# A change to a kernel

A Trainium2 kernel in raw Bass. Each change is traced through the code before it is run; then its result is given, and at the end why.

## The inputs

From the reference program:

~~~python
kernel_name = 'mk_decoder_postln_d1_seqx_r8_f05ee3'
~~~

The reference program's inputs, by name, type and shape:

~~~text
x: float32 [8, 128, 256]
ctx_2048: float32 [8, 128, 256]
L0_attn_ln_g: float32 [256]
L0_attn_ln_b: float32 [256]
L0_attn_Wq: float32 [256, 256]
L0_attn_bq: float32 [256]
L0_attn_Wk: float32 [256, 256]
L0_attn_bk: float32 [256]
L0_attn_Wv: float32 [256, 256]
L0_attn_bv: float32 [256]
L0_attn_Wo: float32 [256, 256]
L0_attn_bo: float32 [256]
L0_xattn_ssm_kernel: float32 [16, 256]
L0_xattn_D: float32 [16]
L0_ffn_W_q: float32 [256, 128]
L0_ffn_keys: float32 [2, 64, 64]
L0_ffn_down_embed: float32 [512, 256]
L0_ffn_up_embed: float32 [512, 256]
L0_ffn_gate_w: float32 [256, 1024]
L0_ffn_up_w: float32 [256, 1024]
L0_ffn_down_w: float32 [1024, 256]
~~~

## The kernel

This version passes the check below. Parts that the changes do not touch are left out, as marked.

~~~python
import concourse.bass as bass
from concourse import mybir
from contextlib import ExitStack
import numpy as np
def decoder_layer(nc, x, ctx_in, wq, wk, wv, wo, taps, w_query, keys, down_embed, up_embed, gate_w, up_w, down_w,
                  cols, rows, out):
    fp32 = mybir.dt.float32
    f32r = mybir.dt.float32r
    bf16 = mybir.dt.bfloat16
    i32 = mybir.dt.int32
    u32 = mybir.dt.uint32
    ALU = mybir.AluOpType
    ACT = mybir.ActivationFunctionType
    AX = mybir.AxisListType
    P = 128
    B, S, D = x.shape
    KC = D // P
    H = 16
# ... lines 19 to 21 left out
    RG = 4
    EPS = 1e-5
    MASKED = -1e30
    ND = HD // 2 + 1
    WR = ND - 2
    YW = HD + WR
    KW = HD + ND - 1
    NPR = ND * HD
    F = gate_w.shape[1]
    FM = F // P
    NE = down_embed.shape[0]
    EC = NE // P
    NK = keys.shape[2]
    TK = 8
    NT = B
    G = 2
    TG = NT // G
    LOWEST = -3.0e38
# ... lines 40 to 42 left out
    with es:
# ... lines 44 to 48 left out
        def sem(name):
            return es.enter_context(nc.semaphore(name))
        def over(ap, at, shape, dt=fp32):
            step = [1]
            for m in reversed(shape[2:]):
                step.insert(0, step[0] * m)
            v = bass.AP(ap.tensor, ap.offset + at, [list(ap.ap[0])] + [[a, m] for a, m in zip(step, shape[1:])])
            assert at + step[0] * shape[1] <= int(np.prod(ap.shape[1:]))
            return v if dt == fp32 else v.bitcast(dt)
        def at(name, home, off, shape, dt=fp32):
            return nc.alloc_sbuf_tensor_at(name, shape, dt, offset=where[home] + 4 * off)
        x_sb = sb("x_sb", [P, B, D])
# ... lines 61 to 69 left out
        key_sb = sb("key_sb", [P, 2, NK])
        gate_sb = sb("gate_sb", [P, KC, F])
        up_sb = sb("up_sb", [P, KC, F])
        down_sb = sb("down_sb", [P, FM, D])
        de_sb = sb("de_sb", [P, EC, D])
        ue_sb = sb("ue_sb", [P, EC, D])
        ident = sb("ident", [P, P])
# ... lines 77 to 94 left out
        avT = sb("avT", [P, KC, P])
# ... lines 96 to 106 left out
        Y = sb("Y", [P, KC, H, B, ND, YW])
        pT = sb("pT", [P, RG, KC, 2, P])
        kv = sb("kv", [P, 2, KC, 2, B, ND, HD])
        x1 = sb("x1", [P, B, D])
        kk = sb("kk", [P, KC, H, B, KW])
        QW = WR + HD + ND - 1
        qq = at("qq", "kT", 0, [P, 2, KC, H, QW])
        z = [over(pT[:, :, :, :, :], 0, [P, KC, TK, H, HD]),
             over(kv[:, :, :, :, :, :, :], 0, [P, KC, TK, H, HD])]
        res2 = at("res2", "kT", 960, [P, 2, D])
# ... lines 117 to 120 left out
        x2 = xb_sb
        x2T = at("x2T", "av", 96, [P, 2, KC, P])
        x2T_hi = at("x2T_hi", "c_sb", 0, [P, KC, B, P], f32r)
# ... lines 124 to 140 stand in the diff
        cnt = sb("cnt", [P, NT, TK])
        cx = sb("cx", [P, NT, TK])
        rk = over(qm_home, 0, [P, 2, TK, NK])
# ... lines 144 to 153 stand in the diff
        deT_lo = at("deT_lo", "kT", 1536, [P, KC, NE], f32r)
        W1 = KC * F
        gate_hi = at("gate_hi", "toep", 0, [P, KC, F], f32r)
        gate_lo = at("gate_lo", "toep", W1, [P, KC, F], f32r)
        up_hi = at("up_hi", "gate_sb", 0, [P, KC, F], f32r)
        up_lo = at("up_lo", "xh", 0, [P, KC, F], f32r)
        down_hi = at("down_hi", "up_sb", 0, [P, FM, D], f32r)
        down_lo = at("down_lo", "kk", 0, [P, FM, D], f32r)
        ue_hi = at("ue_hi", "down_sb", 0, [P, EC, D], f32r)
        ue_lo = at("ue_lo", "down_sb", EC * D, [P, EC, D], f32r)
        es_t = at("es_t", "toep", 0, [P, 2, NE])
        cT_hi = at("cT_hi", "toep", 1024, [P, 2, EC, P], f32r)
        cT_lo = at("cT_lo", "toep", 2048, [P, 2, EC, P], f32r)
        y_out = at("y_out", "toep", 3072, [P, 2, D])
        res4 = at("res4", "toep", 3584, [P, 2, D])
# ... lines 169 to 172 left out
        ps = es.enter_context(nc.psum_tensor("ps", [P, 8, 512], fp32))
        sc_ps = ps[:, 0:RG, :]
        xT_ps = ps[:, 4, 0:D].rearrange("p (c t) -> p c t", c=KC)
        K_ps = xT_ps
        Q_ps = ps[:, 5, 0:D].rearrange("p (c t) -> p c t", c=KC)
        V_ps = ps[:, 5, D:2 * D]
        PV_ps = ps[:, 6, 0:H * (DH + 1)].rearrange("p (h e) -> p h e", h=H)
        avT_ps = ps[:, 6, 0:D].rearrange("p (c t) -> p c t", c=KC)
        wo_ps = ps[:, 6, 0:D]
        CW = B * NPR
        conv_ps = ps[:, 7, 0:CW]
        names = """qkb_r crev_r l_x0 l_x1 l_cols l_rows l_toep0 l_toep1 l_toep2 l_toep3 l_ctx l_wq l_wk l_wv l_wo l_wqr l_key l_gate
        l_up l_down l_de l_ue consts id_r pool_o dve_o ones xb mv1_r var1_r rstd1_r ctxT kk_r toep_r kv_r conv_mm conv_ev y_r
# ... lines 186 to 196 stand in the diff
        def bc(ap, axis, n):
            a = ap.unsqueeze(axis)
            shape = list(a.shape)
# ... lines 200 to 203 left out
        def _(sp):
# ... lines 205 to 220 left out
            for e in range(2):
                sp.dma_start(key_sb[64 * e:64 * e + 64, :, :], keys.rearrange("t d k -> d t k")
                             ).then_inc(s["l_key"], 16)
# ... lines 224 to 231 left out
        def _(pool):
            n = [0]
            def link(ins):
                n[0] += 1
                ins.then_inc(s["pool_o"], 1)
                pool.wait_ge(s["pool_o"], n[0])
            nc.gpsimd.memset(ones_bf[:, :], 1.0).then_inc(s["consts"], 1)
# ... lines 239 to 248 left out
            nc.gpsimd.affine_select(out=mask_qk[:, :], in_=zeros_bf[:, :], compare_op=ALU.is_ge, fill=MASKED,
                                    base=0, pattern=[[-1, P]], channel_multiplier=1).then_inc(s["consts"], 1)
            pool.wait_ge(s["id_r"], 1)
            nc.gpsimd.tensor_copy(ident_bf[:, :], ident[:, :]).then_inc(s["consts"], 1)
# ... lines 253 to 256 left out
            for b in range(B):
                for r in range(RG):
                    pool.wait_ge(s["max_r"], RG * b + r + 1)
# ... lines 260 to 275 left out
                for r in range(RG):
                    pool.wait_ge(s["p_r"], RG * b + r + 1)
# ... lines 278 to 281 left out
                if b == 0:
# ... lines 283 to 288 left out
                    nc.gpsimd.iota(iota_i[:, :], pattern=[[1, NK]], base=0, channel_multiplier=0).then_inc(s["pool_o"], 1)
                    n[0] += 1
                    pool.wait_ge(s["pool_o"], n[0])
                    nc.gpsimd.tensor_copy(iota_f[:, :], iota_i[:, :]).then_inc(s["consts"], 1)
                pool.wait_ge(s["conv_ev"], 2 * KC * (b + 1))
                for c in range(KC):
                    yv = Y[:, c, 2 * b:2 * b + 2, :, 1:1 + WR, :].rearrange("p h b d i -> p (h b) d i")
                    nc.gpsimd.tensor_copy(yv[:, :, :, 0:WR], yv[:, :, :, HD:YW]).then_inc(s["y_r"], 1)
            pool.wait_ge(s["xh_r"], B)
            nc.gpsimd.memset(qm, 0.0).then_inc(s["qm0"], 1)
            attn_rstd(B - 1)
            for c in range(KC):
                pool.wait_ge(s["deT_r"], 2 * (c + 1))
                nc.gpsimd.tensor_tensor(deT_lo[:, c, :], deT[:, c, :], deT_hi[:, c, :], ALU.subtract
                                        ).then_inc(s["deT_lo_r"], 1)
            def wide_low(i):
                pool.wait_ge(s["wide_hi_r"], i + 1)
                w, hi, lo = wide[i]
                nc.gpsimd.tensor_tensor(lo, w, hi, ALU.subtract).then_inc(s["wide_lo_r"], 1)
            def x2_low(b):
                pool.wait_ge(s["x2Ts_r"], 2 * (b + 1))
# ... lines 310 to 326 stand in the diff
                    nc.gpsimd.tensor_scalar(rk[:, t % 2, k, :], iota_f[:, :], f8[:, t, 1, k:k + 1], float(TK - k),
                                            ALU.is_equal, ALU.mult).then_inc(s["rk_r"], 1)
            def rank_and_count(t):
                pool.wait_ge(s["rank_r"], t + 1)
                if t == 0:
                    pool.wait_ge(s["cx_r"], 1)
                nc.gpsimd.tensor_tensor(pd[:, t, :, :], bc(rank[:, t, :], 1, TK), bc(cx[:, t, :], 2, NK), ALU.add
                                        ).then_inc(s["pd1_r"], 1)
            def weigh(t):
                pool.wait_ge(s["pd2_r"], t + 1)
                if t == 0:
                    pool.wait_ge(s["exz_r"], 1)
                nc.gpsimd.tensor_tensor(pd[:, t, :, :], pd[:, t, :, :], bc(ex[:, t, :], 2, NK), ALU.mult
                                        ).then_inc(s["pd3_r"], 1)
# ... lines 341 to 359 stand in the diff
                    last_rstd(t - 1)
            last_rstd(NT - 1)
        @blk.scalar
        def _(act):
# ... lines 364 to 381 left out
            def rounded_cols(b):
# ... lines 383 to 386 left out
                nc.scalar.copy(kT_bf[:, :, :], kT[:, b % 2, :, :]).then_inc(s["qkb_r"], 1)
                nc.scalar.copy(qT_bf[:, :, :, :].rearrange("p c e t -> p (c e t)"),
                               qT[:, b % 2, :, :, :].rearrange("p c e t -> p (c e t)")).then_inc(s["qkb_r"], 1)
            def probs(b, r):
                act.wait_ge(s["st_r"], 2 * b + r // 2 + 1)
                if b >= 1:
                    act.wait_ge(s["pv_r"], RG * (b - 1) + r + 1)
                nc.scalar.activation(pT[:, r, :, :, :].rearrange("p t e q -> p (t e q)"), sc_ps[:, r, :], ACT.Exp
                                     ).then_inc(s["p_r"], 1)
# ... lines 396 to 403 left out
            nc.scalar.copy(x1[:, :, :], view(c_sb[:, :, :], [[D, B], [-1, D]], D - 1)).then_inc(s["crev_r"], 1)
            norm_cols(1)
            for b in range(B):
                act.wait_ge(s["ctxT"], b + 1)
                nc.scalar.copy(kk[:, :, :, b, 0:HD], ps[:, 6 + b % 2, 0:D].rearrange("p (c h i) -> p c h i", c=KC, h=H)
                               ).then_inc(s["kk_r"], 1)
            for b in range(B):
                if b >= 1:
                    conv_out(2 * b, 0)
                    act.wait_ge(s["avT_r"], b)
                    nc.scalar.copy(avT[:, :, :], avT_ps).then_inc(s["avTs_r"], 1)
# ... lines 415 to 418 left out
                for r in range(RG):
# ... lines 420 to 422 left out
                conv_out(2 * b, 1)
                conv_out(2 * b + 1, 0)
# ... lines 425 to 436 stand in the diff
                    act.wait_ge(s["z_r"], 2 * KC * (b - 1))
                src = ps[:, 2 + b % 2, 0:D].rearrange("p (c h i) -> p (c h) i", c=KC, h=H)
                dst = qq[:, b % 2, :, :, :].rearrange("p c h i -> p (c h) i")
                nc.scalar.copy(dst[:, :, WR:WR + HD], src).then_inc(s["qq_r"], 1)
                nc.scalar.copy(dst[:, :, WR + HD:QW], src[:, :, 0:ND - 1]).then_inc(s["qq_r"], 1)
                nc.scalar.copy(dst[:, :, 0:WR], src[:, :, HD - WR:HD]).then_inc(s["qq_r"], 1)
            def x2_cols(b):
                act.wait_ge(s["x2T_r"], b + 1)
                if b >= 2:
                    act.wait_ge(s["qp_r"], b - 1)
                    act.wait_ge(s["x2T_lo_r"], b - 1)
                src = ps[:, 6, 0:D].rearrange("p (c t) -> p c t", c=KC)
                nc.scalar.copy(x2T[:, b % 2, :, :], src).then_inc(s["x2Ts_r"], 1)
                nc.scalar.copy(x2T_hi[:, :, b, :], src).then_inc(s["x2Ts_r"], 1)
            def wide_high(i):
# ... lines 452 to 461 stand in the diff
                act.wait_ge(s["qp_r"], b + 1)
                if b == 0:
                    act.wait_ge(s["qm0"], 1)
                cols = qm[:, 2 * P * b:2 * P * (b + 1)].rearrange("p (t e) -> p t e", e=2)
# ... lines 466 to 479 stand in the diff
                    route_cols(b - 2)
# ... lines 481 to 487 stand in the diff
                g, m = divmod(u, FM)
                nc.scalar.copy(hT_hi[:, m, 512 * g:512 * (g + 1)], gs[:, u % 3, :]).then_inc(s["h_hi_r"], 1)
            gate_silu(0)
            x2_cols(B - 1)
            route_cols(B - 2)
# ... lines 493 to 510 stand in the diff
                                         ew[:, :, :, :].rearrange("p t a b -> p (t a b)"), ACT.Exp
                                         ).then_inc(s["ex_r"], 1)
                    nc.scalar.activation(ex[:, :, :], ex[:, :, :], ACT.Exp).then_inc(s["ex_r"], 1)
                    nc.scalar.activation(ey[:, :, :], ey[:, :, :], ACT.Exp).then_inc(s["ex_r"], 1)
            def gate_expert(t):
                act.wait_ge(s["ed_r"], t + 1)
                if t >= 2:
# ... lines 518 to 542 stand in the diff
                link(V.bn_stats(stat1[:, b, :], x_sb[:, b, :]))
                V.bn_aggr(mv1[:, b, :], stat1[:, b, :]).then_inc(s["mv1_r"], 1)
            def xhat(b):
                if b >= 2:
                    dve.wait_ge(s["xT_r"], b - 1)
                V.tensor_scalar(xh[:, b % 2, :], x_sb[:, b, :], mv1[:, b, 0:1], rstd1[:, b:b + 1], ALU.subtract,
                                ALU.mult).then_inc(s["xh_r"], 1)
            def kv_products(b):
                if b >= 2:
                    dve.wait_ge(s["conv_mm"], 2 * KC * (b - 1))
                for c in range(KC):
                    src = kk[:, c, 2 * b:2 * b + 2, :, 0:HD]
                    V.tensor_tensor(kv[:, b % 2, c, :, :, :, :].rearrange("p h b d i -> p (h b) d i"),
                                    view(src, [[KW, 2 * B], [0, ND], [1, HD]]),
                                    view(src, [[KW, 2 * B], [1, ND], [1, HD]]), ALU.mult).then_inc(s["kv_r"], 1)
            def q_cols(b):
# ... lines 559 to 561 left out
                for c in range(KC):
                    for e in range(2):
                        V.tensor_scalar(qT[:, b % 2, c, e, :], Q_ps[:, c, :], bq_col[:, c:c + 1],
                                        head_sel[:, e:e + 1], ALU.add, ALU.mult).then_inc(s["q_r"], 1)
            def v_rows(b):
                dve.wait_ge(s["v_r"], b + 1)
                if b >= 2:
                    dve.wait_ge(s["pv_r"], RG * (b - 1))
                V.tensor_tensor(vext[:, b % 2, :, 0:DH], V_ps.rearrange("p (h e) -> p h e", h=H),
                                bv_row[:, :].rearrange("p (h e) -> p h e", h=H), ALU.add).then_inc(s["vv_r"], 1)
            def row_max(b, r):
                if r == 0:
                    dve.wait_ge(s["sc_r"], b + 1)
                if b >= 1:
                    dve.wait_ge(s["shift_r"], RG * (b - 1) + r + 1)
# ... lines 577 to 579 left out
            def attn_norm(b):
                dve.wait_ge(s["pv_r"], RG * (b + 1))
                link(V.reciprocal(rsum[:, :], PV_ps[:, :, DH]))
                if b >= 1:
                    dve.wait_ge(s["avT_r"], b)
                V.tensor_tensor(av[:, :].rearrange("p (h e) -> p h e", h=H), PV_ps[:, :, 0:DH],
                                bc(rsum[:, :], 2, DH), ALU.mult).then_inc(s["av_r"], 1)
            def attn_res(b):
                dve.wait_ge(s["wo_r"], b + 1)
                if b == 0:
                    dve.wait_ge(s["xb"], 1)
                V.tensor_tensor(res[:, :], wo_ps, xb_sb[:, b, :], ALU.add).then_inc(s["res_r"], 1)
                dve.wait_ge(s["res_r"], b + 1)
                link(V.bn_stats(stat2[:, :], res[:, :]))
                link(V.bn_aggr(mv2[:, :], stat2[:, :]))
                V.tensor_scalar(var2[:, :], mv2[:, 1:2], EPS, None, ALU.add).then_inc(s["var2_r"], 1)
            def attn_out(b):
                dve.wait_ge(s["rstd2_r"], b + 1)
                V.tensor_scalar(x1[:, b, :], res[:, :], mv2[:, 0:1], rstd2[:, :], ALU.subtract, ALU.mult
                                ).then_inc(s["x1_r"], 1)
            def skip_weights(g):
                dve.wait_ge(s[f"l_toep{g}"], 16)
                for h in range(4 * g, 4 * g + 4):
                    V.scalar_tensor_tensor(toep[:, h, 0:P], anti[:, :], skip_row[:, h:h + 1], toep[:, h, 0:P],
                                           ALU.mult, ALU.add).then_inc(s["toep_r"], 1)
            def variances(b0, b1):
# ... lines 606 to 608 left out
                V.tensor_scalar(var1[:, b0:b1], mv1[:, b0:b1, 1], EPS, None, ALU.add).then_inc(s["var1_r"], 1)
# ... lines 610 to 624 left out
            for b in range(B):
# ... lines 626 to 642 left out
                if b >= 1:
                    attn_res(b - 1)
                if b + 1 < B:
                    q_cols(b + 1)
                if b >= 1:
                    attn_out(b - 1)
                if b + 1 < B:
                    v_rows(b + 1)
                if b + 2 < B:
# ... lines 652 to 660 stand in the diff
                    if b == 0:
                        dve.wait_ge(s["y_r"], KC * B)
                    if b >= 2:
                        dve.wait_ge(s["red_r"], b - 1)
                row = B * ND * YW
                yb = Y[:, c, :, b, :, :]
                q0 = qq[:, b % 2, c, :, :]
                V.tensor_tensor(z[b % 2][:, c, 0:ND, :, :], view(yb, [[YW, ND], [row, H], [1, HD]], WR),
                                view(q0, [[1, ND], [QW, H], [1, HD]], WR), ALU.mult).then_inc(s["z_r"], 1)
                V.tensor_tensor(z[b % 2][:, c, ND:TK, :, :], view(yb, [[YW - 1, WR], [row, H], [1, HD]], YW + WR - 1),
                                view(q0, [[-1, WR], [QW, H], [1, HD]], WR - 1), ALU.mult).then_inc(s["z_r"], 1)
            def cross_res(b):
                dve.wait_ge(s["red_r"], b + 1)
                r = res2[:, b % 2, :]
                link(V.tensor_tensor(r, ps[:, 4 + b % 2, 0:D], x1[:, b, :], ALU.add))
                link(V.bn_stats(stat3[:, :], r))
                link(V.bn_aggr(mv3[:, :], stat3[:, :]))
                V.tensor_scalar(var3[:, :], mv3[:, 1:2], EPS, None, ALU.add).then_inc(s["var3_r"], 1)
            def cross_out(b):
# ... lines 680 to 688 stand in the diff
                    cross_products(b + 2, 0)
                cross_out(b)
                if b + 2 < B:
                    cross_products(b + 2, 1)
            def hidden(u):
# ... lines 694 to 725 stand in the diff
                            ALU.subtract).then_inc(s["ein_r"], 1)
            V.tensor_tensor(ex[:, :, :], rt[:, :, 0, 0:TK], bc(v8[:, :, 0, 0], 2, TK), ALU.subtract
                            ).then_inc(s["ein_r"], 1)
            V.tensor_tensor(ey[:, :, :], rt[:, :, 1, :], bc(v8[:, :, 1, 0], 2, NK), ALU.subtract
                            ).then_inc(s["ein_r"], 1)
            link(V.tensor_tensor(sel[:, :, :, :], pair_r[:, :, :, :], pair[:, :, :, :], ALU.not_equal))
            link(V.tensor_reduce(cnt[:, :, :], sel[:, :, :, :], AX.X, ALU.add))
            hidden(10)
            link(V.tensor_tensor(tmp[:, :, :, :], bc(f8[:, :, 0, :], 2, TK),
                                 view(iota_f[:, 0:TK], [[0, NT], [1, TK], [0, TK]]), ALU.is_equal))
            link(V.tensor_tensor(tmp[:, :, :, :], tmp[:, :, :, :], bc(cnt[:, :, :], 2, TK), ALU.mult))
# ... lines 737 to 745 stand in the diff
            link(V.tensor_tensor(tmp[:, :, :, :], bc(fx64[:, :, :], 3, TK), bc(f8[:, :, 1, :], 2, TK), ALU.add))
            fl = "p t a b -> p (t a b)"
            link(V.scalar_tensor_tensor(tmp[:, :, :, :].rearrange(fl), tmp[:, :, :, :].rearrange(fl), float(NE - 1),
                                        ew[:, :, :, :].rearrange(fl), ALU.is_ge, ALU.mult))
            link(V.tensor_reduce(p511[:, :], tmp[:, :, :, :], AX.XY, ALU.add))
# ... lines 751 to 764 stand in the diff
                                       ALU.is_gt, ALU.mult).then_inc(s["pd2_r"], 1)
            def combine(t):
                dve.wait_ge(s["pd3_r"], t + 1)
                link(V.tensor_copy(pd[:, t, TK - 1, NK - 1:NK], p511[:, t:t + 1]))
# ... lines 769 to 783 stand in the diff
                link(V.tensor_tensor(r, ps[:, t % 2, 0:D], x2[:, t, :], ALU.add))
                link(V.bn_stats(stat4[:, :], r))
                link(V.bn_aggr(mv4[:, :], stat4[:, :]))
                V.tensor_scalar(var4[:, :], mv4[:, 1:2], EPS, None, ALU.add).then_inc(s["var4_r"], 1)
# ... lines 788 to 790 left out
                V.tensor_scalar(y_out[:, t % 2, :], r, mv4[:, 0:1], rstd4[:, :], ALU.subtract, ALU.mult
                                ).then_inc(s["yo_r"], 1)
            def combined_low(t):
                dve.wait_ge(s["cTs_r"], t + 1)
# ... lines 795 to 811 stand in the diff
        @blk.tensor
        def _(pe):
            M = nc.tensor.matmul
            T = nc.tensor.transpose
            def x_transpose(b):
# ... lines 817 to 819 left out
                for c in range(KC):
                    last = T(xT_ps[:, c, :], xh[:, b % 2, c * P:(c + 1) * P], ident[:, :])
# ... lines 822 to 848 left out
            def scores(b):
                pe.wait_ge(s["qkb_r"], 2 * (b + 1))
                if b >= 1:
                    pe.wait_ge(s["p_r"], RG * b)
# ... lines 853 to 862 left out
            def scores_t(b, half):
                pe.wait_ge(s["shift_r"], RG * b + 2 * half + 2)
# ... lines 865 to 874 left out
            def values(b, r):
                pe.wait_ge(s["pm_r"], RG * b + r + 1)
# ... lines 877 to 886 left out
            def out_project(b):
                pe.wait_ge(s["av_r"], b + 1)
                if b == 0:
                    pe.wait_ge(s["l_wo"], 16)
                for c in range(KC):
                    last = T(avT_ps[:, c, :], av[:, c * P:(c + 1) * P], ident[:, :])
                last.then_inc(s["avT_r"], 1)
            def out_project2(b):
                pe.wait_ge(s["avTs_r"], b + 1)
                for c in range(KC):
                    last = M(wo_ps, avT[:, c, :], w_sb["o"][:, c, :], start=(c == 0), stop=(c == KC - 1))
                last.then_inc(s["wo_r"], 1)
# ... lines 899 to 923 left out
            pe.wait_ge(s["consts"], 1)
# ... lines 925 to 930 left out
            pe.wait_ge(s["consts"], 3)
            for b in range(B):
# ... lines 933 to 938 left out
                else:
# ... lines 940 to 943 left out
                    out_project2(b - 1)
# ... lines 945 to 957 left out
                if b + 1 < B:
                    project_values(b + 1)
# ... lines 960 to 973 stand in the diff
                    pe.wait_ge(s["qq_r"], 3 * (b - 1))
                for c in range(KC):
                    last = T(ps[:, 2 + b % 2, c * P:(c + 1) * P], x1[:, b, c * P:(c + 1) * P], ident[:, :])
                last.then_inc(s["x1T_r"], 1)
            def cross_sum(b):
# ... lines 979 to 981 left out
                for c in range(KC):
                    for t in range(TK):
                        last = M(ps[:, 4 + b % 2, c * P:(c + 1) * P], z[b % 2][:, c, t, :, :].rearrange("p h j -> p (h j)"), ident[:, :],
                                 start=(t == 0), stop=(t == TK - 1))
                last.then_inc(s["red_r"], 1)
            def x2_transpose(b):
# ... lines 988 to 990 left out
                for c in range(KC):
                    last = T(ps[:, 6, c * P:(c + 1) * P], x2[:, b, c * P:(c + 1) * P], ident[:, :])
                last.then_inc(s["x2T_r"], 1)
            def route_query(b):
                pe.wait_ge(s["x2Ts_r"], 2 * b + 1)
                if b >= 1:
                    pe.wait_ge(s["qm_r"], 2 * b)
                else:
                    pe.wait_ge(s["l_wqr"], 16)
# ... lines 1000 to 1007 stand in the diff
                cross_sum(b)
                if b >= 1:
# ... lines 1010 to 1022 stand in the diff
                if m == 0:
                    pe.wait_ge(s["x2T_lo_r"], TG * (g + 1))
                if u == 1:
                    pe.wait_ge(s["x2_r"], B)
                if u == 2:
                    pe.wait_ge(s["qm_r"], 2 * B)
                if u >= 3:
                    pe.wait_ge(s["h_r"], u - 2)
# ... lines 1031 to 1054 stand in the diff
                if t >= 2:
                    pe.wait_ge(s["es_r"], t - 1)
                last = split_products(ps[:, 6 + t % 2, :], [
                    (x2T_hi[:, k, t, :], x2T_lo[:, k, t, :], deT_hi[:, k, :], deT_lo[:, k, :]) for k in range(KC)])
                last.then_inc(s["ed_r"], 1)
            def expert_transpose(t):
                pe.wait_ge(s["c_r"], t + 1)
                if t >= 2:
                    pe.wait_ge(s["cT_lo_r"], t - 1)
                for e in range(EC):
                    last = T(ps[:, 4 + t % 2, e * P:(e + 1) * P], es_t[:, t % 2, e * P:(e + 1) * P], ident[:, :])
# ... lines 1066 to 1089 stand in the diff
                last.then_inc(s["o_r"], 1)
def kernel(**inputs):
    import numpy as np
# ... lines 1093 to 1101 left out
    data['columns'] = np.ascontiguousarray(np.stack([v.reshape(-1, 128).T for v in per_channel], axis=1))
# ... lines 1103 to 1112 left out
~~~

## The check

Each version is built for the chip and then run in the instruction-level simulator with its race detector on. The run must end, and the outputs must be finite and agree with the reference within bounds. A version can fail by a data race, a semaphore race, a deadlock, NaN or inf, wrong values, a read of memory that it has not written, or a refusal by the build. The simulator fills memory that was never written with NaN and refuses most reads of bytes that still belong to an earlier tile.

## Change 1, to the kernel above

~~~diff
--- before.py
+++ after.py
@@ -124,17 +124,19 @@
         x2T_lo = at("x2T_lo", "w_q", 0, [P, KC, B, P], f32r)
         qm_home = x_sb[:, :, :]
         qm = over(qm_home, 0, [P, 2 * B * P])
-        rt = over(kk[:, :, :, :, :], 0, [P, NT, 2, NK])
+        FT = FM * B * P
+        pd = at("pd", "Y", 2 * FT, [P, NT, TK, NK])
+        rt = at("rt", "kk", 2048, [P, NT, 2, NK])
         v8 = sb("v8", [P, NT, 2, TK])
         i8 = sb("i8", [P, NT, 2, TK], u32)
         f8 = sb("f8", [P, NT, 2, TK])
         fx64 = sb("fx64", [P, NT, TK])
-        pair = over(kk[:, :, :, :, :], 1024, [P, NT, TK, TK])
+        pair = over(pd[:, :, :, :], 4 * 512, [P, NT, TK, TK])
         m8 = sb("m8", [P, NT, TK])
-        pair_r = over(kk[:, :, :, :, :], 1536, [P, NT, TK, TK])
-        sel = over(kk[:, :, :, :, :], 2048, [P, NT, TK, TK])
+        pair_r = over(pd[:, :, :, :], 5 * 512, [P, NT, TK, TK])
+        sel = over(pd[:, :, :, :], 6 * 512, [P, NT, TK, TK])
         ew = at("ew", "de_sb", 0, [P, NT, TK, TK])
-        tmp = over(kk[:, :, :, :, :], 2560, [P, NT, TK, TK])
+        tmp = over(pd[:, :, :, :], 7 * 512, [P, NT, TK, TK])
         zs = sb("zs", [P, NT])
         rz = sb("rz", [P, NT])
         p511 = sb("p511", [P, NT])
@@ -144,10 +146,8 @@
         rank = at("rank", "de_sb", 512, [P, NT, NK])
         ex = sb("ex", [P, NT, TK])
         ey = at("ey", "av", 96, [P, NT, NK])
-        FT = FM * B * P
         hT_hi = at("hT_hi", "Y", 0, [P, FM, B * P], f32r)
         hT_lo = at("hT_lo", "Y", FT, [P, FM, B * P], f32r)
-        pd = at("pd", "Y", 2 * FT, [P, NT, TK, NK])
         gs = at("gs", "kT", 0, [P, 3, 512])
         deT = at("deT", "toep", 3072, [P, KC, NE])
         deT_hi = sb("deT_hi", [P, KC, NE], f32r)
@@ -186,11 +186,20 @@
         xh_r xT_r xnT_r kp_r qp0_r v_r q_r k_r vv_r sc_r max_r shift_r st_r p_r pv_r av_r avT_r avTs_r wo_r res_r var2_r
         rstd2_r x1_r x1T_r qq_r z_r red_r var3_r rstd3_r x2_r x2T_r x2Ts_r qp_r qm_r rt_r rts_r gu_r gs_r h_r
         ein_r ex_r pd_r ed_r es_r c_r cT_r cTs_r o_r var4_r rstd4_r yo_r stored f8_r cx_r rk_r rank_r pd1_r pd2_r pd3_r exz_r pm_r act_o deT_ps deT_r deT_lo_r qm0 wide_hi_r
-        wide_lo_r x2T_lo_r down_hi_r down_lo_r ue_hi_r ue_lo_r h_hi_r h_lo_r cT_lo_r""".split()
+        wide_lo_r x2T_lo_r h_lop_r h_hi_r h_lo_r cT_lo_r""".split()
         def piece(w, i):
             return w[:, :, :].rearrange("p c n -> p (c n)")[:, 512 * i:512 * (i + 1)]
         wide = [(piece(gate_sb, i), piece(gate_hi, i), piece(gate_lo, i)) for i in range(4)] + [
-            (piece(up_sb, i), piece(up_hi, i), piece(up_lo, i)) for i in range(4)]
+            (piece(up_sb, i), piece(up_hi, i), piece(up_lo, i)) for i in range(4)] + [
+            (piece(down_sb, i), piece(down_hi, i), piece(down_lo, i)) for i in range(4)] + [
+            (piece(ue_sb, i), piece(ue_hi, i), piece(ue_lo, i)) for i in range(2)]
+        NW = len(wide)
+        pool_units = (5, 7, 9, 11, 13, 15)
+        def wait_low(eng, u):
+            on_pool = sum(v <= u for v in pool_units)
+            eng.wait_ge(s["h_lo_r"], u + 1 - on_pool)
+            if on_pool:
+                eng.wait_ge(s["h_lop_r"], on_pool)
         s = {n: sem(n) for n in names}
         def view(ap, dims, off=0):
             return bass.AP(ap.tensor, ap.offset + off, [list(ap.ap[0])] + dims)
@@ -310,17 +319,18 @@
                 nc.gpsimd.tensor_tensor(x2T_lo[:, :, b, :], x2T[:, b % 2, :, :], x2T_hi[:, :, b, :], ALU.subtract
                                         ).then_inc(s["x2T_lo_r"], 1)
             wide_low(0)
+            wide_low(1)
             for b in range(B):
                 pool.wait_ge(s["var3_r"], b + 1)
                 nc.gpsimd.tensor_tensor(rstd3[:, :], var3[:, :], power[:, 0:1], ALU.pow).then_inc(s["rstd3_r"], 1)
-                if b + 1 < len(wide):
-                    wide_low(b + 1)
+                wide_low(b + 2)
                 if b >= 1:
                     x2_low(b - 1)
             x2_low(B - 1)
             def ranks(t):
                 if t == 0:
-                    pool.wait_ge(s["f8_r"], 1)
+                    pool.wait_ge(s["rt_r"], 2)
+                pool.wait_ge(s["f8_r"], t + 1)
                 if t >= 2:
                     pool.wait_ge(s["rank_r"], t - 1)
                 for k in range(TK):
@@ -341,19 +351,35 @@
             def last_rstd(t):
                 pool.wait_ge(s["var4_r"], t + 1)
                 nc.gpsimd.tensor_tensor(rstd4[:, :], var4[:, :], power[:, 0:1], ALU.pow).then_inc(s["rstd4_r"], 1)
+            def hidden_low(u):
+                pool.wait_ge(s["h_hi_r"], u + 1)
+                g, m = divmod(u, FM)
+                nc.gpsimd.tensor_tensor(hT_lo[:, m, 512 * g:512 * (g + 1)], gs[:, u % 3, :],
+                                        hT_hi[:, m, 512 * g:512 * (g + 1)], ALU.subtract).then_inc(s["h_lop_r"], 1)
+            for i in range(B + 2, NW):
+                wide_low(i)
             ranks(0)
             ranks(1)
+            ranks(2)
+            ranks(3)
+            hidden_low(5)
+            ranks(4)
+            hidden_low(7)
+            ranks(5)
+            hidden_low(9)
+            ranks(6)
+            hidden_low(11)
+            ranks(7)
+            hidden_low(13)
             rank_and_count(0)
-            ranks(2)
             weigh(0)
+            hidden_low(15)
             rank_and_count(1)
-            ranks(3)
+            rank_and_count(2)
             weigh(1)
             for t in range(NT):
-                if t + 2 < NT:
-                    rank_and_count(t + 2)
-                if t + 4 < NT:
-                    ranks(t + 4)
+                if t + 3 < NT:
+                    rank_and_count(t + 3)
                 if t + 2 < NT:
                     weigh(t + 2)
                 if t >= 1:
@@ -425,12 +451,6 @@
                 if b + 1 < B:
                     rounded_cols(b + 1)
                 conv_out(2 * b + 1, 1)
-            act.wait_ge(s["avT_r"], B)
-            nc.scalar.copy(avT[:, :, :], avT_ps).then_inc(s["avTs_r"], 1)
-            act.wait_ge(s["deT_ps"], 1)
-            for c in range(KC):
-                nc.scalar.copy(deT[:, c, :], ps[:, c, :]).then_inc(s["deT_r"], 1)
-                nc.scalar.copy(deT_hi[:, c, :], ps[:, c, :]).then_inc(s["deT_r"], 1)
             def cross_query_rows(b):
                 act.wait_ge(s["x1T_r"], b + 1)
                 if b >= 2:
@@ -452,10 +472,13 @@
                 if i == 0:
                     act.wait_ge(s["l_gate"], 16)
                     act.wait_ge(s["l_up"], 16)
-                if i == 3:
+                if i == 2:
                     act.wait_ge(s["deT_lo_r"], KC)
-                if i == 4:
-                    act.wait_ge(s["wide_lo_r"], 4)
+                if i % 4 == 0 and i:
+                    act.wait_ge(s["wide_lo_r"], i)
+                if i == 8:
+                    act.wait_ge(s["l_down"], 16)
+                    act.wait_ge(s["l_ue"], 16)
                 w, hi, lo = wide[i]
                 nc.scalar.copy(hi, w).then_inc(s["wide_hi_r"], 1)
             def route_cols(b):
@@ -466,14 +489,24 @@
                 for e in range(2):
                     nc.scalar.copy(cols[64 * e:64 * e + 64, :, e], ps[64 * e:64 * e + 64, 7, 0:P]
                                    ).then_inc(s["qm_r"], 1)
+            def routing_scores(i):
+                act.wait_ge(s["rt_r"], i + 1)
+                nc.scalar.copy(rt[:, 4 * i:4 * i + 4, :, :].rearrange("p t a k -> p (t a k)"), ps[:, i, :]
+                               ).then_inc(s["rts_r"], 1)
             cross_query_rows(0)
+            act.wait_ge(s["avT_r"], B)
+            nc.scalar.copy(avT[:, :, :], avT_ps).then_inc(s["avTs_r"], 1)
             cross_query_rows(1)
+            act.wait_ge(s["deT_ps"], 1)
+            for c in range(KC):
+                nc.scalar.copy(deT[:, c, :], ps[:, c, :]).then_inc(s["deT_r"], 1)
+                nc.scalar.copy(deT_hi[:, c, :], ps[:, c, :]).then_inc(s["deT_r"], 1)
             wide_high(0)
+            wide_high(1)
             for b in range(B):
                 if b + 2 < B:
                     cross_query_rows(b + 2)
-                if b + 1 < len(wide):
-                    wide_high(b + 1)
+                wide_high(b + 2)
                 if b >= 1:
                     x2_cols(b - 1)
                 if b >= 2:
@@ -481,7 +514,7 @@
             def gate_silu(u):
                 act.wait_ge(s["gu_r"], u + 1)
                 if u >= 3:
-                    act.wait_ge(s["h_lo_r"], u - 2)
+                    wait_low(act, u - 3)
                 nc.scalar.activation(gs[:, u % 3, :], ps[:, 2 + 2 * (u % 3), :], ACT.Silu).then_inc(s["gs_r"], 1)
             def hidden_high(u):
                 act.wait_ge(s["h_r"], u + 1)
@@ -493,18 +526,13 @@
             gate_silu(1)
             hidden_high(0)
             route_cols(B - 1)
-            act.wait_ge(s["rt_r"], 1)
-            for i in range(2):
-                nc.scalar.copy(rt[:, 4 * i:4 * i + 4, :, :].rearrange("p t a k -> p (t a k)"), ps[:, i, :]
-                               ).then_inc(s["rts_r"], 1)
+            for i in range(B + 2, NW):
+                wide_high(i)
+            routing_scores(0)
+            routing_scores(1)
             for u in range(2, G * FM):
                 gate_silu(u)
                 hidden_high(u - 1)
-                if 2 <= u < 6:
-                    if u == 2:
-                        act.wait_ge(s["l_down"], 16)
-                        act.wait_ge(s["wide_lo_r"], 8)
-                    nc.scalar.copy(piece(down_hi, u - 2), piece(down_sb, u - 2)).then_inc(s["down_hi_r"], 1)
                 if u == 10:
                     act.wait_ge(s["ein_r"], 3)
                     nc.scalar.activation(ew[:, :, :, :].rearrange("p t a b -> p (t a b)"),
@@ -518,25 +546,28 @@
                     act.wait_ge(s["cT_r"], t - 1)
                 nc.scalar.activation(es_t[:, t % 2, :], ps[:, 6 + t % 2, :], ACT.Silu).then_inc(s["es_r"], 1)
             hidden_high(G * FM - 1)
-            act.wait_ge(s["down_lo_r"], 4)
-            act.wait_ge(s["l_ue"], 16)
-            nc.scalar.copy(ue_hi[:, :, :], ue_sb[:, :, :]).then_inc(s["ue_hi_r"], 1)
-            gate_expert(0)
-            gate_expert(1)
-            for t in range(NT):
+            def combined_high(t):
                 act.wait_ge(s["cT_r"], t + 1)
                 if t >= 2:
                     act.wait_ge(s["o_r"], t - 1)
                 nc.scalar.copy(cT_hi[:, t % 2, :, :].rearrange("p c t -> p (c t)"), ps[:, 4 + t % 2, :]
                                ).then_inc(s["cTs_r"], 1)
+            gate_expert(0)
+            gate_expert(1)
+            combined_high(0)
+            for t in range(NT):
+                if t + 1 < NT:
+                    combined_high(t + 1)
                 if t + 2 < NT:
                     gate_expert(t + 2)
         @blk.vector
         def _(dve):
             n = [0]
-            def link(ins):
+            def note(ins):
                 n[0] += 1
                 ins.then_inc(s["dve_o"], 1)
+            def link(ins):
+                note(ins)
                 dve.wait_ge(s["dve_o"], n[0])
             V = nc.vector
             def stats1(b):
@@ -652,9 +683,6 @@
                     if b == 0:
                         dve.wait_ge(s["rstd1_r"], 2)
                     xhat(b + 2)
-            attn_norm(B - 1)
-            attn_res(B - 1)
-            attn_out(B - 1)
             def cross_products(b, c):
                 if c == 0:
                     dve.wait_ge(s["qq_r"], 3 * (b + 1))
@@ -680,9 +708,13 @@
                 dve.wait_ge(s["rstd3_r"], b + 1)
                 V.tensor_scalar(x2[:, b, :], res2[:, b % 2, :], mv3[:, 0:1], rstd3[:, :], ALU.subtract, ALU.mult
                                 ).then_inc(s["x2_r"], 1)
-            for b in range(2):
-                for c in range(KC):
-                    cross_products(b, c)
+            attn_norm(B - 1)
+            for c in range(KC):
+                cross_products(0, c)
+            attn_res(B - 1)
+            attn_out(B - 1)
+            for c in range(KC):
+                cross_products(1, c)
             for b in range(B):
                 cross_res(b)
                 if b + 2 < B:
@@ -694,32 +726,43 @@
                 dve.wait_ge(s["gs_r"], u + 1)
                 V.tensor_tensor(gs[:, u % 3, :], ps[:, 3 + 2 * (u % 3), :], gs[:, u % 3, :], ALU.mult
                                 ).then_inc(s["h_r"], 1)
-                if u >= 1:
+                if u >= 1 and u - 1 not in pool_units:
                     hidden_low(u - 1)
             def hidden_low(u):
                 dve.wait_ge(s["h_hi_r"], u + 1)
                 g, m = divmod(u, FM)
                 V.tensor_tensor(hT_lo[:, m, 512 * g:512 * (g + 1)], gs[:, u % 3, :],
                                 hT_hi[:, m, 512 * g:512 * (g + 1)], ALU.subtract).then_inc(s["h_lo_r"], 1)
+            def best_keys(t):
+                dve.wait_ge(s["rts_r"], t // 4 + 1)
+                note(V.max(v8[:, t, 0, :], rt[:, t, 0, :]))
+                link(V.max(v8[:, t, 1, :], rt[:, t, 1, :]))
+                note(V.max_index(i8[:, t, 0, :], v8[:, t, 0, :], rt[:, t, 0, :]))
+                link(V.max_index(i8[:, t, 1, :], v8[:, t, 1, :], rt[:, t, 1, :]))
+                V.tensor_copy(f8[:, t, :, :], i8[:, t, :, :]).then_inc(s["f8_r"], 1)
+            def rank_sum(t):
+                dve.wait_ge(s["rk_r"], TK * (t + 1))
+                V.tensor_reduce(rank[:, t, :], view(rk[:, t % 2, :, :], [[1, NK], [NK, TK]]), AX.X, ALU.add
+                                ).then_inc(s["rank_r"], 1)
+            dve.wait_ge(s["consts"], 4)
             hidden(0)
             hidden(1)
-            dve.wait_ge(s["rts_r"], 2)
-            dve.wait_ge(s["consts"], 4)
-            for u in range(NT):
-                if u >= 2:
-                    hidden(u)
-                link(V.max(v8[:, u, 0, :], rt[:, u, 0, :]))
-                link(V.max(v8[:, u, 1, :], rt[:, u, 1, :]))
-                link(V.max_index(i8[:, u, 0, :], v8[:, u, 0, :], rt[:, u, 0, :]))
-                link(V.max_index(i8[:, u, 1, :], v8[:, u, 1, :], rt[:, u, 1, :]))
+            for t in range(NT):
+                best_keys(t)
+                if t >= 1:
+                    hidden(t + 1)
+                if t in (3, 5, 7):
+                    rank_sum(t // 2 - 1)
+            dve.wait_ge(s["f8_r"], NT)
             link(V.tensor_tensor(pair[:, :, :, :], bc(v8[:, :, 0, :], 3, TK), bc(v8[:, :, 1, :], 2, TK), ALU.add))
-            V.tensor_copy(f8[:, :, :, :], i8[:, :, :, :]).then_inc(s["f8_r"], 1)
-            dve.wait_ge(s["f8_r"], 1)
-            hidden(8)
+            rank_sum(3)
             for t in range(NT):
-                pr = pair[:, t, :, :].rearrange("p a b -> p (a b)")
-                link(V.max(m8[:, t, :], pr))
-                link(V.match_replace(pair_r[:, t, :, :].rearrange("p a b -> p (a b)"), m8[:, t, :], pr, LOWEST))
+                note(V.max(m8[:, t, :], pair[:, t, :, :].rearrange("p a b -> p (a b)")))
+            dve.wait_ge(s["dve_o"], n[0])
+            for t in range(NT):
+                note(V.match_replace(pair_r[:, t, :, :].rearrange("p a b -> p (a b)"), m8[:, t, :],
+                                     pair[:, t, :, :].rearrange("p a b -> p (a b)"), LOWEST))
+            dve.wait_ge(s["dve_o"], n[0])
             hidden(9)
             V.tensor_tensor(ew[:, :, :, :].rearrange("p t a b -> p t (a b)"),
                             pair[:, :, :, :].rearrange("p t a b -> p t (a b)"), bc(m8[:, :, 0], 2, TK * TK),
@@ -737,9 +780,11 @@
             V.tensor_reduce(cx[:, :, :], tmp[:, :, :, :], AX.X, ALU.add).then_inc(s["cx_r"], 1)
             dve.wait_ge(s["cx_r"], 1)
             hidden(11)
+            rank_sum(4)
             dve.wait_ge(s["ex_r"], 3)
             link(V.tensor_tensor(ew[:, :, :, :], ew[:, :, :, :], sel[:, :, :, :], ALU.mult))
             hidden(12)
+            rank_sum(5)
             link(V.tensor_reduce(zs[:, :], ew[:, :, :, :], AX.XY, ALU.add))
             link(V.reciprocal(rz[:, :], zs[:, :]))
             link(V.tensor_scalar(fx64[:, :, :], f8[:, :, 0, :], float(NK), None, ALU.mult))
@@ -751,14 +796,6 @@
             link(V.tensor_tensor(p511[:, :], p511[:, :], rz[:, :], ALU.mult))
             V.tensor_tensor(ex[:, :, :], ex[:, :, :], bc(rz[:, :], 2, TK), ALU.mult).then_inc(s["exz_r"], 1)
             hidden(13)
-            for i in range(4):
-                dve.wait_ge(s["down_hi_r"], i + 1)
-                V.tensor_tensor(piece(down_lo, i), piece(down_sb, i), piece(down_hi, i), ALU.subtract
-                                ).then_inc(s["down_lo_r"], 1)
-            def rank_sum(t):
-                dve.wait_ge(s["rk_r"], TK * (t + 1))
-                V.tensor_reduce(rank[:, t, :], view(rk[:, t % 2, :, :], [[1, NK], [NK, TK]]), AX.X, ALU.add
-                                ).then_inc(s["rank_r"], 1)
             def select(t):
                 dve.wait_ge(s["pd1_r"], t + 1)
                 V.scalar_tensor_tensor(pd[:, t, :, :], pd[:, t, :, :], TK + 0.5, bc(ey[:, t, :], 1, TK),
@@ -769,15 +806,13 @@
                 dve.wait_ge(s["es_r"], t + 1)
                 V.tensor_tensor(es_t[:, t % 2, :], es_t[:, t % 2, :], pd[:, t, :, :].rearrange("p a b -> p (a b)"),
                                 ALU.mult).then_inc(s["c_r"], 1)
-            rank_sum(0)
-            rank_sum(1)
             hidden(14)
+            rank_sum(6)
             select(0)
-            rank_sum(2)
             hidden(15)
-            hidden_low(15)
-            dve.wait_ge(s["ue_hi_r"], 1)
-            V.tensor_tensor(ue_lo[:, :, :], ue_sb[:, :, :], ue_hi[:, :, :], ALU.subtract).then_inc(s["ue_lo_r"], 1)
+            rank_sum(7)
+            for t in (1, 2):
+                select(t)
             def last_norm(t):
                 dve.wait_ge(s["o_r"], t + 1)
                 r = res4[:, t % 2, :]
@@ -795,17 +830,16 @@
                 V.tensor_tensor(cT_lo[:, t % 2, :, :].rearrange("p c t -> p (c t)"), ps[:, 4 + t % 2, :],
                                 cT_hi[:, t % 2, :, :].rearrange("p c t -> p (c t)"), ALU.subtract
                                 ).then_inc(s["cT_lo_r"], 1)
-            select(1)
-            rank_sum(3)
             combine(0)
+            combine(1)
+            combined_low(0)
             for t in range(NT):
-                combined_low(t)
+                if t + 1 < NT:
+                    combined_low(t + 1)
+                if t + 3 < NT:
+                    select(t + 3)
                 if t + 2 < NT:
-                    select(t + 2)
-                if t + 1 < NT:
-                    combine(t + 1)
-                if t + 4 < NT:
-                    rank_sum(t + 4)
+                    combine(t + 2)
                 if t >= 1:
                     last_norm(t - 1)
             last_norm(NT - 1)
@@ -960,14 +994,6 @@
                 values(b, 2)
                 conv(2 * b + 1, 1)
                 values(b, 3)
-            out_project(B - 1)
-            out_project2(B - 1)
-            pe.wait_ge(s["l_de"], 16)
-            pe.wait_ge(s["p_r"], RG * B)
-            for c in range(KC):
-                for e in range(EC):
-                    last = T(ps[:, c, e * P:(e + 1) * P], de_sb[:, e, c * P:(c + 1) * P], ident[:, :])
-            last.then_inc(s["deT_ps"], 1)
             def cross_queries(b):
                 pe.wait_ge(s["x1_r"], b + 1)
                 if b >= 2:
@@ -1000,8 +1026,16 @@
                 for c in range(KC):
                     last = M(ps[:, 7, 0:P], wqr_sb[:, c, :], x2T[:, b % 2, c, :], start=(c == 0), stop=(c == KC - 1))
                 last.then_inc(s["qp_r"], 1)
+            pe.wait_ge(s["p_r"], RG * B)
             cross_queries(0)
             cross_queries(1)
+            out_project(B - 1)
+            pe.wait_ge(s["l_de"], 16)
+            for c in range(KC):
+                for e in range(EC):
+                    last = T(ps[:, c, e * P:(e + 1) * P], de_sb[:, e, c * P:(c + 1) * P], ident[:, :])
+            last.then_inc(s["deT_ps"], 1)
+            out_project2(B - 1)
             for b in range(B):
                 if b + 2 < B:
                     cross_queries(b + 2)
@@ -1010,13 +1044,24 @@
                     x2_transpose(b - 1)
                 if b >= 2:
                     route_query(b - 2)
+            def routing(i):
+                if i == 0:
+                    pe.wait_ge(s["deT_r"], 2 * KC)
+                    pe.wait_ge(s["l_key"], 32)
+                    pe.wait_ge(s["qm_r"], 2 * B)
+                for t in range(4 * i, 4 * i + 4):
+                    for a in range(2):
+                        c0 = (t % 4) * 2 * NK + a * NK
+                        col = (a * NT + t) * P
+                        last = M(ps[:, i, c0:c0 + NK], qm[:, col:col + P], key_sb[:, a, :], start=True, stop=True)
+                last.then_inc(s["rt_r"], 1)
             def split_products(dst, terms, start=True, stop=True):
                 for i, (a_hi, a_lo, b_hi, b_lo) in enumerate(terms):
                     M(dst, a_lo, b_hi, start=(start and i == 0), stop=False)
                     M(dst, a_hi, b_hi, start=False, stop=False)
                     last = M(dst, a_hi, b_lo, start=False, stop=(stop and i == len(terms) - 1))
                 return last
-            def gate_up(u):
+            def gate_up(u, halves=(0, 1)):
                 g, m = divmod(u, FM)
                 if u == 0:
                     pe.wait_ge(s["wide_lo_r"], 8)
@@ -1031,24 +1076,21 @@
                 for a, (hi, lo) in enumerate(((gate_hi, gate_lo), (up_hi, up_lo))):
                     ms = slice(m * P, (m + 1) * P)
                     gt = slice(TG * g, TG * (g + 1))
+                    if a not in halves:
+                        continue
                     last = split_products(ps[:, 2 + 2 * (u % 3) + a, :], [
                         (hi[:, k, ms], lo[:, k, ms], x2T_hi[:, k, gt, :].rearrange("p b t -> p (b t)"),
                          x2T_lo[:, k, gt, :].rearrange("p b t -> p (b t)")) for k in range(KC)])
-                last.then_inc(s["gu_r"], 1)
+                if 1 in halves:
+                    last.then_inc(s["gu_r"], 1)
             gate_up(0)
             x2_transpose(B - 1)
             route_query(B - 2)
-            gate_up(1)
+            gate_up(1, (0,))
             route_query(B - 1)
-            pe.wait_ge(s["deT_lo_r"], KC)
-            pe.wait_ge(s["qm_r"], 2 * B)
-            pe.wait_ge(s["l_key"], 32)
-            for t in range(NT):
-                for a in range(2):
-                    c0 = (t % 4) * 2 * NK + a * NK
-                    col = (a * NT + t) * P
-                    last = M(ps[:, t // 4, c0:c0 + NK], qm[:, col:col + P], key_sb[:, a, :], start=True, stop=True)
-            last.then_inc(s["rt_r"], 1)
+            gate_up(1, (1,))
+            routing(0)
+            routing(1)
             for u in range(2, G * FM):
                 gate_up(u)
             def expert_in(t):
@@ -1066,24 +1108,23 @@
                 last.then_inc(s["cT_r"], 1)
             pe.wait_ge(s["h_r"], G * FM)
             pe.wait_ge(s["rts_r"], 2)
+            pe.wait_ge(s["deT_lo_r"], KC)
             expert_in(0)
             expert_in(1)
             expert_transpose(0)
-            pe.wait_ge(s["down_lo_r"], 4)
-            pe.wait_ge(s["h_lo_r"], G * FM)
+            pe.wait_ge(s["wide_lo_r"], NW)
+            wait_low(pe, G * FM - 1)
             for t in range(NT):
                 if t + 1 < NT:
                     expert_transpose(t + 1)
+                if t + 2 < NT:
+                    expert_in(t + 2)
                 if t >= 2:
                     pe.wait_ge(s["yo_r"], t - 1)
                 ts = slice(t * P, (t + 1) * P)
                 split_products(ps[:, t % 2, 0:D], [(hT_hi[:, m, ts], hT_lo[:, m, ts], down_hi[:, m, :],
                                                     down_lo[:, m, :]) for m in range(FM)], stop=False)
-                if t + 2 < NT:
-                    expert_in(t + 2)
                 pe.wait_ge(s["cT_lo_r"], t + 1)
-                if t == 0:
-                    pe.wait_ge(s["ue_lo_r"], 1)
                 last = split_products(ps[:, t % 2, 0:D], [(cT_hi[:, t % 2, e, :], cT_lo[:, t % 2, e, :],
                                                            ue_hi[:, e, :], ue_lo[:, e, :]) for e in range(EC)],
                                       start=False)
~~~

### Trace

1. The diff in order.
- Layout: `rt` moves to kk+2048. `pd` is declared earlier at Y+2*FT. `pair`, `pair_r`, `sel`, `tmp` move into pd[4..7].
- Names: adds `h_lop_r`, drops the four down/ue semaphores. `wide` grows to 14 pieces. `wait_low` splits low parts between `h_lo_r` and `h_lop_r`.
- Pool: `wide_low` runs one piece further ahead, `ranks` waits `rt_r` 2 and `f8_r` t+1, units 5,7,..,15 of `hidden_low` are added, and the tail is reordered.
- ACT: avT and deT copies move behind `cross_query_rows(0)` and `(1)`; new `wide_high` guards; `routing_scores`, `combined_high`.
- DVE: `note`, `best_keys`, `rank_sum` spread out, `cross_products(0)` before `attn_res(B-1)`, new tail.
- PE: `cross_queries` before `out_project(B-1)`, `routing(i)`, split `gate_up(1)`, `expert_in(t+2)` earlier.

2. Sizes. D=256, KC=2, H=16, HD=8, ND=5, WR=3, YW=11, KW=12, B=NT=8, F=1024, FM=8, NE=512, NK=64. In words from Y: Y has 14080, pT 2048 (to 16128), kv 2560 (to 18688), x1 2048 (to 20736), and kk 3072. FT is 8192, so hT_hi is 0..8192, hT_lo 8192..16384, pd 16384..20480. `over` asserts 3584+512 <= 4096, which holds.

3. Does `rt` clash with `down_lo`? `down_lo` takes kk 0..2048 and `rt` takes 2048..3072, exactly the end of kk. They are disjoint, and `kv_products` finished with kk long before.

4. Do `pair`..`tmp` (18432..20480) hit live x1? x1 is last read by `cross_res(7)` and `cross_queries(7)`. `cross_res` links its read, and the PE read precedes `x1T_r`, qq, z and `red_r` 8. `z[1]` ends at 18176. On the other side, `rank_and_count(4)` overwrites pair in Pool's t=1 trip, after `weigh(0)` waited `exz_r`, which follows every use of pair, sel and tmp. pd[7], holding `tmp`, comes later still. Closed.

5. `wide` overlays. gate_lo piece 2 starts at toep+3072, on deT. `wide_high(2)` waits `deT_lo_r` 2, and `wide_low(2)` waits `wide_hi_r` 3. up_hi over gate_sb: i=4 waits `wide_lo_r` 4. down_hi over up_sb: i=8 waits 8, plus `l_down` and `l_ue`. ue_hi over down_sb[0:1024] and ue_lo over [1024:2048]: i=12 waits 12. Every source piece has then been read.

6. Can these guards deadlock? ACT trip b=2 waits for `wide_low(3)`, in Pool trip b=1 after `var3_r` 2. That needs `cross_res(1)`, fed by `qq_r` values from ACT trips up to 0. ACT trip b=6 waits for `wide_low(7)`, in Pool trip 5 after `var3_r` 6; it needs `cross_sum(5)` and rows from ACT trips up to 4. Pool's earlier `x2_low(4)` needs are met by `x2_cols` in ACT trip 5. Pieces 10..13 alternate ACT then Pool without DVE. No cycle.

7. End of attention. PE waits `p_r` 32 before banks 2 and 3 are written, then `out_project(7)` waits `av_r` 8, which follows DVE's read of PV in bank 6. deT transposes use banks 0 and 1, also behind `p_r` 32. `cross_products(0)` writes z[0] over pT after `attn_norm(7)` waited `pv_r` 32; z[1] over kv is safe because the last conv precedes the last values on PE, and matmuls complete in program order by the Trainium skill's TensorE page. ACT's order rows(0), avT, rows(1), deT differs from PE's releases (`x1T_r` 1, `x1T_r` 2, `avT_r` 8, `deT_ps`) but is served by them, since none of them waits for these ACT copies; `out_project2(7)` waits `avTs_r` 8, and `attn_res` waits `wo_r`. Pool reaches `attn_rstd(7)` after its y copies, so `y_r` 16 does not depend on it.

8. Is routing safe in banks 0 and 1? `routing(0)` waits `deT_r` 4, `qm_r` 16 and `l_key` 32. ACT reads bank 0 after `rt_r` 1 while PE writes bank 1, so there is no bank collision. `rk` overlays qm; `ranks(0)` waits `rt_r` 2, so both routing groups have read it.

9. Split `gate_up(1)`: both calls wait `x2_r` 8 before banks 4 and 5. PE then needs `qm_r` 14 for `route_query(7)`, given by `route_cols(6)` before ACT's `gate_silu(1)`. `gu_r` is incremented only by the half containing 1. Closed.

10. `wait_low`. For u=5: `h_lo_r` 5, `h_lop_r` 1. For u=15: 10 and 6. DVE produces exactly units 0-4,6,8,10,12,14. For `gate_silu(8)`, Pool's `hidden_low(5)` sits after `ranks(3)`, needing `rank_r` 2, given by `rank_sum(1)` after `hidden(6)`. `hidden(8)` is then possible. `gate_silu(10)` needs unit 7, after `ranks(4)`, needing `rank_r` 3, given after `hidden(8)`. Unit 9 follows `ranks(5)`, needing `rank_r` 4 from `rank_sum(3)`. Unit 11 follows `ranks(6)`, needing `rank_r` 5 after `hidden(11)`, and `gate_silu(14)` wants it. Unit 13 follows `ranks(7)`, needing `rank_r` 6 after `hidden(12)`. `select(0)` waits `rank_and_count(0)`, which needs only `hidden_high(13)` beforehand. Unit 15 needs `hidden(15)`, which does not wait for Pool past `weigh(0)`; `weigh(0)` gets `pd2_r` 1 from `select(0)` and `exz_r` earlier.

11. DVE hazards. `note` then `link` waits for both increments, so v8 is complete before `max_index`, and i8 before the f8 copy. `f8_r` 8 is waited before `f8` is used. `m8` is waited for all eight maxima before `match_replace`, then all eight of those before `ew` and `sel`. `rank_sum` writes de_sb 512..1024, disjoint from ew at 0..512. Its inputs wait `rk_r`, and reuse of a slot of `rk` waits `rank_r` t-1.

12. Tail. PE trip t: transpose(t+1) needs `c_r` t+2 from `combine(t+1)` in DVE trip t-1; `expert_in(t+2)` needs `es_r` t+1. ACT trip t: `combined_high(t+1)` needs `cT_r` t+2 and `o_r` t, produced by PE trip t-1, whose `cT_lo_r` t comes from DVE trip t-2. DVE `select(t+3)` needs `rank_and_count(t+3)`, after Pool's `last_rstd(t-2)`, fed by `last_norm(t-2)` in DVE trip t-1. `weigh(t+2)` needs `select(t+2)`, trip t-1. At t=0, selects 1 and 2 and combines 0 and 1 precede the loop. PE trip 2 waits `yo_r` 1 from DVE trip 1. At t=7 the bounded branches vanish and `last_norm(7)` ends it. es_t, cT and banks 4 to 7 alternate under `cT_r`, `o_r`, `cT_lo_r` and `es_r`.

13. Forecast: no fault follows from the printed lines. The riskiest new access is Pool's `hidden_low` reading gs while ACT refills that slot three units later; `wait_low(act, u - 3)` closes it. Next is pair inside pd, closed by `exz_r` before the later `rank_and_count` calls. A small remainder lies in the left-out lines.

Verdict before the run: it passes the check (chance of passing: 84 in 100).

### Result

The version passed the check.

## Why change 1 passed

A near version failed with a data race:

~~~text
RaceCondition: Single-core race (core 0)
WRITE(x_sb) without proper synchronization with prior op READ(x_sb) which is PE instruction #805, but this WRITE is only synchronized with PE instructions through #804.
Prior Instruction I-3092 :  PE Matmult out=[dt.float32@ps_set+512:[[4096, 128], [1, 64]]] in=[dt.float32@key_sb_set:[[128, 128], [1, 64]], dt.float32@x_sb_set+512:[[2048, 128], [1, 128]]] start_tensor_calc=True stop_tensor_calc=True tile_size=(128, 128) tile_position=(0, 0) 
[cut]
~~~

From that version to this one:

~~~diff
--- before.py
+++ after.py
@@ -329,4 +329,6 @@
             x2_low(B - 1)
             def ranks(t):
+                if t == 0:
+                    pool.wait_ge(s["rt_r"], 2)
                 pool.wait_ge(s["f8_r"], t + 1)
                 if t >= 2:
@@ -755,5 +757,4 @@
             link(V.tensor_tensor(pair[:, :, :, :], bc(v8[:, :, 0, :], 3, TK), bc(v8[:, :, 1, :], 2, TK), ALU.add))
             rank_sum(3)
-            hidden(8)
             for t in range(NT):
                 note(V.max(m8[:, t, :], pair[:, t, :, :].rearrange("p a b -> p (a b)")))
~~~

The place most likely to break is `rk = over(qm_home, 0, [P, 2, TK, NK])`. It shares `x_sb` with `qm`, which the routing matmuls read.

Slot 0 of `rk` is words 0..512 and slot 1 is 512..1024. With a=0, t=0..3 read 0..512 in `routing(0)`, and t=4..7 read 512..1024 in `routing(1)`.

`pool.wait_ge(s["f8_r"], t + 1)` covers only the first group: `best_keys(0)` and `best_keys(1)` wait for `rts_r` 1, which implies `rt_r` 1. So `ranks(1)` could write slot 1 while `routing(1)` still reads it.

The near version lacked `pool.wait_ge(s["rt_r"], 2)`. Its message shows a matmul reading `x_sb_set+512` into `ps_set+512`. That is bank 1 with t=4, a=0, the first matmul of `routing(1)`. The write was ordered only through #804, likely the last matmul of `routing(0)`. The message does not print the write; it is likely the first one of `ranks(1)`. The repair also drops a second `hidden(8)`, a repeat of the call that the `best_keys` loop makes at t=7; it writes `gs`, not `x_sb`, so it has no part in this message.

In the passing version the wait stands at t=0 on Pool, ahead of both slots' writes. The last matmul of each group increments `rt_r`, and the Trainium skill's TensorE page says matmuls complete in program order, so 2 covers every read. The deciding rule comes from the code's overlay and counts, and the message confirms it.

On a chip. No chip run of this version is shown, and a pass in the simulator leaves that open.

The trace in hindsight. The forecast was right. Step 8 decided it: "`ranks(0)` waits `rt_r` 2, so both routing groups have read it". Step 13 nevertheless left this overlay out of its riskiest accesses.

Step 6 is false in "Pool's earlier `x2_low(4)`": in Pool trip 5 `wide_low(7)` comes before `x2_low(4)`. The earlier call is `x2_low(3)`, served by `x2_cols(3)` in ACT trip 4, so no cycle follows. In step 12, "produced by PE trip t-1" holds for `o_r` t alone: `cT_r` t+2 comes from `expert_transpose(t + 1)` in PE trip t, which waits only for `combine(t+1)` and `cT_lo_r` t, both from earlier DVE trips, so the conclusion stands.

The adjacency of Y, pT, kv, x1 and kk in steps 2 and 4 rests on the left-out allocator. The pass settles, for the simulator, the doubts about `pair` inside `pd` and about the Pool units of `hidden_low`.

To carry over. When a change splits one completion into per-group increments and lets a consumer start after the first group, list every buffer laid over the producer's inputs, and check that each overwrite waits for the last group that reads those bytes.
